# Same-engine ordering on the Vector engine in a raw-semaphore two-layer GNN kernel: row bookkeeping, first message table, hand-over to the aggregation loop

A Trainium2 kernel in raw Bass, reviewed for correctness before it was run.

## The reference

~~~python
import numpy as np
import jax
import jax.numpy as jnp
def _softmax(x, axis=-1):
    return jax.nn.softmax(x, axis=axis)
def _gelu(x):
    return jax.nn.gelu(x, approximate=True)
def _silu(x):
    return jax.nn.silu(x)
def _sigmoid(x):
    return jax.nn.sigmoid(x)
def _layernorm(x, axis=-1, eps=1e-05):
    m = jnp.mean(x, axis=axis, keepdims=True)
    v = jnp.var(x, axis=axis, keepdims=True)
    return (x - m) / jnp.sqrt(v + eps)
def _scatter_add(tgt, idx, src, axis=0):
    return tgt.at[idx].add(src)
def _segment_sum(src, seg, n):
    return jax.ops.segment_sum(src, seg, n)
kernel_name = 'mk_gnn_preln_d2_gnn_r8_c30648'
def setup_inputs(seed: int=0):
    np.random.seed(seed)
    _w = jnp.asarray
    def _rec_inputs():
        import jax
        import jax.numpy as jnp
        _gk = jax.random.key(seed)
        x = -0.0003713 + 1 * jax.random.normal(jax.random.fold_in(_gk, 1), (12500, 256), jnp.float32)
        src = jax.random.randint(jax.random.fold_in(_gk, 2), (200000,), 0, 12500, jnp.int32)
        dst = jax.random.randint(jax.random.fold_in(_gk, 3), (200000,), 0, 12500, jnp.int32)
        _o = jnp.argsort(dst, stable=True)
        src = src[_o]
        dst = dst[_o]
        return (x, src, dst)
    x, src, dst = _rec_inputs()
    def _L0_gnn_setup():
        import jax, jax.numpy as jnp
        import numpy as np
        N_NODES = 6250
        N_EDGES = 100000
        D_IN = 256
        D_H = 256
        def _gcn_conv(x, W, b, src, dst, n):
            h = x @ W
            ones = jnp.ones(src.shape[0], dtype=x.dtype)
            deg = jax.ops.segment_sum(ones, dst, num_segments=n)
            dinv = jnp.where(deg > 0, jax.lax.rsqrt(deg), 0.0)
            norm = dinv[src] * dinv[dst]
            msgs = h[src] * norm[:, None]
            out = jax.ops.segment_sum(msgs, dst, num_segments=n)
            return out + b
        key = jax.random.key(seed)
        ks = jax.random.split(key, 10)
        s = 1.0 / np.sqrt(D_H)
        x = jax.random.normal(ks[0], (N_NODES, D_IN), dtype=jnp.float32)
        edge_index = jax.random.randint(ks[1], (2, N_EDGES), 0, N_NODES, dtype=jnp.int64)
        return {'x': x, 'edge_index': edge_index, 'W_pre': jax.random.normal(ks[2], (D_IN, D_H), dtype=jnp.float32) * s, 'b_pre': jnp.zeros((D_H,), dtype=jnp.float32), 'W1': jax.random.normal(ks[3], (D_H, D_H), dtype=jnp.float32) * s, 'b1': jnp.zeros((D_H,), dtype=jnp.float32), 'W2': jax.random.normal(ks[4], (D_H, D_H), dtype=jnp.float32) * s, 'b2': jnp.zeros((D_H,), dtype=jnp.float32), 'W_post': jax.random.normal(ks[5], (D_H, D_H), dtype=jnp.float32) * s, 'b_post': jnp.zeros((D_H,), dtype=jnp.float32)}
    _L0_gnn_all = _L0_gnn_setup()
    _L0_gnn_in = {k: v for k, v in _L0_gnn_all.items() if k in ('W_pre', 'b_pre', 'W1', 'b1', 'W2', 'b2', 'W_post', 'b_post')}
    del _L0_gnn_all
    def _L1_gnn_setup():
        import jax, jax.numpy as jnp
        import numpy as np
        N, IN_CH, HEADS, OUT_CH, E = (6250, 256, 4, 64, 100000)
        key = jax.random.key(seed)
        k1, k2, k3, k4, k5 = jax.random.split(key, 5)
        x = jax.random.normal(k1, (N, IN_CH), dtype=jnp.float32)
        edge_index = jax.random.randint(k2, (2, E), 0, N, dtype=jnp.int64)
        bw = float(np.sqrt(6.0 / (IN_CH + HEADS * OUT_CH)))
        ba = float(np.sqrt(6.0 / (HEADS + OUT_CH)))
        weight = jax.random.uniform(k3, (IN_CH, HEADS * OUT_CH), jnp.float32, -bw, bw)
        attn_l = jax.random.uniform(k4, (HEADS, OUT_CH), jnp.float32, -ba, ba)
        attn_r = jax.random.uniform(k5, (HEADS, OUT_CH), jnp.float32, -ba, ba)
        return {'x': x, 'edge_index': edge_index, 'weight': weight, 'attn_l': attn_l, 'attn_r': attn_r}
    _L1_gnn_all = _L1_gnn_setup()
    _L1_gnn_in = {k: v for k, v in _L1_gnn_all.items() if k in ('weight', 'attn_l', 'attn_r')}
    del _L1_gnn_all
    return {'x': x, 'src': src, 'dst': dst, 'L0_gnn_W_pre': _L0_gnn_in['W_pre'], 'L0_gnn_b_pre': _L0_gnn_in['b_pre'], 'L0_gnn_W1': _L0_gnn_in['W1'], 'L0_gnn_b1': _L0_gnn_in['b1'], 'L0_gnn_W2': _L0_gnn_in['W2'], 'L0_gnn_b2': _L0_gnn_in['b2'], 'L0_gnn_W_post': _L0_gnn_in['W_post'], 'L0_gnn_b_post': _L0_gnn_in['b_post'], 'L1_gnn_weight': _L1_gnn_in['weight'], 'L1_gnn_attn_l': _L1_gnn_in['attn_l'], 'L1_gnn_attn_r': _L1_gnn_in['attn_r']}
def reference(x, src, dst, L0_gnn_W_pre, L0_gnn_b_pre, L0_gnn_W1, L0_gnn_b1, L0_gnn_W2, L0_gnn_b2, L0_gnn_W_post, L0_gnn_b_post, L1_gnn_weight, L1_gnn_attn_l, L1_gnn_attn_r):
    import jax
    import jax.numpy as jnp
    def _L0_gnn_ref(x, edge_index, W_pre, b_pre, W1, b1, W2, b2, W_post, b_post):
        import jax, jax.numpy as jnp
        import numpy as np
        N_NODES = 6250
        N_EDGES = 100000
        D_IN = 256
        D_H = 256
        def _gcn_conv(x, W, b, src, dst, n):
            h = x @ W
            ones = jnp.ones(src.shape[0], dtype=x.dtype)
            deg = jax.ops.segment_sum(ones, dst, num_segments=n)
            dinv = jnp.where(deg > 0, jax.lax.rsqrt(deg), 0.0)
            norm = dinv[src] * dinv[dst]
            msgs = h[src] * norm[:, None]
            out = jax.ops.segment_sum(msgs, dst, num_segments=n)
            return out + b
        n = x.shape[0]
        loops = jnp.arange(n, dtype=edge_index.dtype)
        src = jnp.concatenate([edge_index[0], loops])
        dst = jnp.concatenate([edge_index[1], loops])
        h = x @ W_pre + b_pre
        h = _gcn_conv(h, W1, b1, src, dst, n)
        h = jax.nn.relu(h)
        h = _gcn_conv(h, W2, b2, src, dst, n)
        h = jax.nn.relu(h)
        y = h @ W_post + b_post
        return y
    def _L1_gnn_ref(x, edge_index, weight, attn_l, attn_r):
        import jax, jax.numpy as jnp
        import numpy as np
        N, IN_CH, HEADS, OUT_CH, E = (6250, 256, 4, 64, 100000)
        heads, out_ch = attn_l.shape
        n = x.shape[0]
        xt = jnp.matmul(x, weight).reshape(-1, heads, out_ch)
        row, col = (edge_index[0], edge_index[1])
        alpha_l = jnp.einsum('ehd,hd->eh', xt[row], attn_l)
        alpha_r = jnp.einsum('ehd,hd->eh', xt[col], attn_r)
        alpha = jax.nn.softmax(jax.nn.leaky_relu(alpha_l + alpha_r, 0.01), axis=1)
        tmp = jnp.einsum('nh,nhd->nd', alpha[:n], xt[col[:n]])
        out = jnp.broadcast_to(tmp[:, None, :], (n, heads, out_ch))
        return out.reshape(n, heads * out_ch)
    edge_index = jnp.stack([src, dst])
    h = jnp.maximum(_layernorm(x, axis=-1), 0.0)
    x = x + _L0_gnn_ref(h, edge_index, L0_gnn_W_pre, L0_gnn_b_pre, L0_gnn_W1, L0_gnn_b1, L0_gnn_W2, L0_gnn_b2, L0_gnn_W_post, L0_gnn_b_post)
    h = jnp.maximum(_layernorm(x, axis=-1), 0.0)
    x = x + _L1_gnn_ref(h, edge_index, L1_gnn_weight, L1_gnn_attn_l, L1_gnn_attn_r)
    return x
_drawn_inputs = setup_inputs
def setup_inputs(seed=0):
    import zlib
    import numpy as np
    out = dict(_drawn_inputs(seed))
    spreads = {'L0_gnn_b_pre': (0.0, 0.1),
     'L0_gnn_b1': (0.0, 0.1),
     'L0_gnn_b2': (0.0, 0.1),
     'L0_gnn_b_post': (0.0, 0.1)}
    factors = {}
    for name, (base, spread) in spreads.items():
        noise = np.random.default_rng([zlib.crc32(name.encode()), seed]).standard_normal(out[name].shape)
        drawn = base * np.exp(spread * noise) if base else spread * noise
        out[name] = jnp.asarray(drawn.astype(out[name].dtype))
    for name, factor in factors.items():
        out[name] = (out[name] * factor).astype(out[name].dtype)
    return out
~~~

## The kernel before

This version failed with a data race:

~~~text
RaceCondition: Single-core race (core 0)
WRITE(sb_big) without proper synchronization with prior op WRITE(sb_big) which is DVE instruction #301, but this WRITE is only synchronized with DVE instructions through #299.
Prior Instruction I-53602 : DVE Memset out=[dt.float32@sb_big_set+14832:[[17200, 1], [1, 800]]] mode=Const constant=0 
Current Instruction I-53603 : DVE Memset out=[dt.float32@sb_big_set+15232:[[17200, 1], [1, 98]]] mode=Const constant=1065353216 
~~~

~~~python
from contextlib import ExitStack
from math import ceil, sqrt
from types import SimpleNamespace
import numpy as np
import concourse.bass as bass
from concourse import mybir
ALU = mybir.AluOpType
ACT = mybir.ActivationFunctionType
AX = mybir.AxisListType
F32 = mybir.dt.float32
I32 = mybir.dt.int32
BF16 = mybir.dt.bfloat16
P = 128
N = 12500
E = 200000
D = 256
NT = 98
NP = NT * P
LAST = N - (NT - 1) * P
ET = 1563
PAD_DST = 16384
K = 19
TMAX = ET - K
RING = 48
TW = D + 1
XW = D + 4
GROUP = 7
NG = NT // GROUP
OHC = 262
NOH = 6
NSEM = 16
WORK = 3900
EPS = 1e-5
SLOPE = 0.01
HW = 12
HOFF = 5
def bounds():
    lb, ub = [], []
    for j in range(NT):
        p = min(1.0, P * j / N)
        b = min(8, ceil(5.0 * sqrt(E * p * (1 - p)) / P) + 1) if j else 0
        lb.append(max(0, min(16 * j - b, TMAX)))
        ub.append(max(0, min(16 * j + b, TMAX)))
    return lb, ub
LB, UB = bounds()
class Chain:
    def __init__(self, eng, sem):
        self.eng, self.sem, self.n = eng, sem, 0
    def did(self, ins):
        ins.then_inc(self.sem, 1)
        self.n += 1
    def sync(self):
        self.eng.wait_ge(self.sem, self.n)
    def step(self, ins):
        self.did(ins)
        self.sync()
def oh_chunk(c):
    return c * OHC, min(ET, (c + 1) * OHC)
def views(c, nc):
    t = SimpleNamespace()
    def sb(name, shape, dt=F32):
        return c.enter_context(nc.sbuf_tensor("sb_" + name, shape, dt))
    def take(base, off, shape, dt=F32):
        n = int(np.prod(shape))
        words = n if dt != BF16 else (n + 1) // 2
        a = base[:, off:off + words]
        if dt != F32:
            a = a.bitcast(dt)
        if len(shape) == 2:
            a = a.rearrange("p (a b) -> p a b", b=shape[1])
        return a, off + words
    t.X = sb("X", [P, NT, D])
    big = sb("big", [P, RING * TW + 2 * K * P])
    t.srci = sb("srci", [P, ET], I32)
    t.dstf = sb("dstf", [P, ET])
    t.Wc = sb("Wc", [P, 2, D])
    t.W2 = sb("W2", [P, 2, D])
    t.Wp = sb("Wp", [P, 2, D])
    t.WG = sb("WG", [P, 2, D + 8])
    t.ident = sb("ident", [P, P])
    t.iota = sb("iota", [P, P])
    t.bW = sb("bW", [P, D])
    t.b1 = sb("b1", [P, D])
    t.b2 = sb("b2", [P, D])
    t.bp = sb("bp", [1, D])
    t.onesr = sb("onesr", [1, P])
    t.onesc = sb("onesc", [P, 1])
    t.dinv = sb("dinv", [P, NT])
    t.tj = sb("tj", [1, NT], I32)
    t.flag = sb("flag", [1, 1], I32)
    t.win = sb("win", [P, 2, K])
    t.small = sb("small", [P, 32])
    t.bpre = t.small[:, 16:18]
    work = sb("work", [P, WORK])
    t.ring, _ = take(big, 0, [RING, TW])
    t.ring3, _ = take(big, 0, [RING * TW // XW, XW])
    t.S, _ = take(big, RING * TW, [2 * K, P])
    o = 0
    t.OH = []
    for _ in range(2):
        v, o = take(big, o, [28, OHC], BF16)
        t.OH.append(v)
    t.zero, o = take(big, o, [528], BF16)
    t.Eq, o = take(big, o, [8, P])
    t.deg16, o = take(big, o, [784])
    t.cbase, o = take(big, o, [ET])
    t.WpreT, o = take(big, o, [2, D])
    t.W1, o = take(big, o, [2, D])
    assert o <= RING * TW, o
    o = RING * TW
    t.loi, o = take(big, o, [ET], I32)
    t.hii, o = take(big, o, [ET], I32)
    t.lob, o = take(big, o, [1564], BF16)
    t.hlb, o = take(big, o, [1564], BF16)
    assert o <= RING * TW + 2 * K * P, o
    o = RING * TW
    t.m = []
    for _ in range(10):
        v, o = take(big, o, [NT])
        t.m.append(v)
    t.attn, o = take(big, o, [2, D])
    t.prod, o = take(big, o, [D])
    t.bpx, o = take(big, o, [2 * P])
    t.mean, o = take(big, o, [NT])
    t.rstd, o = take(big, o, [NT])
    t.degs, o = take(big, o, [NT + 1])
    t.uns, o = take(big, o, [1])
    t.lbub, o = take(big, o, [2, NT])
    t.row, o = take(big, o, [8, 100])
    t.rowi, o = take(big, o, [100], I32)
    assert o <= RING * TW + 2 * K * P, o
    o = 0
    t.Y, o = take(work, o, [2, TW + 1])
    t.self, o = take(work, o, [2, TW])
    t.YT, o = take(work, o, [2, D])
    t.out, o = take(work, o, [2, D])
    t.U, o = take(work, o, [D])
    t.UT, o = take(work, o, [D])
    t.H, o = take(work, o, [D])
    t.HT, o = take(work, o, [D])
    t.G3, o = take(work, o, [2, D + 8])
    assert o <= WORK, o
    o = 0
    t.dsti, o = take(work, o, [ET], I32)
    t.dstn, o = take(work, o, [ET], I32)
    t.st, o = take(work, o, [NT, 6])
    assert o <= WORK, o
    o = 0
    t.dsti98, o = take(work, o, [NT], I32)
    t.al, o = take(work, o, [NT, 4])
    t.z, o = take(work, o, [GROUP, 4])
    t.z2, o = take(work, o, [GROUP, 4])
    t.zm, o = take(work, o, [GROUP, 1])
    t.tmp, o = take(work, o, [GROUP, 64])
    return t
def semaphores(c, nc):
    s = SimpleNamespace()
    names = (
        "dst dstn src cb eq cst wt w1 bias late x97 prep z chunk wait_v act pe_z hist deg16 degT degs"
        " col colc stat sqv sq dg flag wc wcc bpx bw bwc wl sd tact tdve Y agg S T TC Z U R T2 TC2 Z2"
        " X1 ve sdev rs H T3 TC3 Z3 G3c self0 self1 out0 out1 g30 g31 ex exq fin outs"
    ).split()
    for n in names:
        s.__dict__[n] = c.enter_context(nc.semaphore("s_" + n))
    s.x = [c.enter_context(nc.semaphore(f"s_x{g}")) for g in range(NG)]
    s.t1 = [c.enter_context(nc.semaphore(f"s_t1_{g}")) for g in range(6)]
    s.g = [c.enter_context(nc.semaphore(f"s_g{g}")) for g in range(NSEM)]
    s.ga = [c.enter_context(nc.semaphore(f"s_ga{g}")) for g in range(NSEM)]
    s.self = [s.self0, s.self1]
    s.out = [s.out0, s.out1]
    s.g3 = [s.g30, s.g31]
    return s
def bcast_rows(row, n):
    return row.partition_broadcast(n)
def sp_begin(sp, t, s, a):
    sp.dma_start(t.dsti, a.dstT).then_inc(s.dst, 16)
    sp.dma_start(t.cbase, bcast_rows(a.cbase, P)).then_inc(s.cb, 16)
    sp.dma_start(t.dstn, a.dstN).then_inc(s.dstn, 16)
    sp.dma_start(t.WpreT, a.W_preT.rearrange("(c p) d -> p c d", p=P)).then_inc(s.w1, 16)
    sp.dma_start(t.W1, a.W1.rearrange("(c p) d -> p c d", p=P)).then_inc(s.w1, 16)
    sp.dma_start(t.Eq[0:16], a.Eq).then_inc(s.eq, 16)
    sp.dma_start(t.ident[:, :], a.ident).then_inc(s.cst, 16)
    for g in range(NG):
        n = GROUP if g < NG - 1 else GROUP - 1
        r = g * GROUP * P
        sp.dma_start(
            t.X[:, g * GROUP:g * GROUP + n, :],
            a.x[r:r + n * P, :].rearrange("(t p) d -> p t d", p=P),
        ).then_inc(s.x[g], 16)
        if g == 1:
            sp.dma_start(t.srci[:, :], a.srcT).then_inc(s.src, 16)
            sp.dma_start(t.WG[:, :, 0:D], a.weight.rearrange("(c p) d -> p c d", p=P)).then_inc(s.wt, 16)
            sp.dma_start(t.bpre, a.bpre2).then_inc(s.wt, 16)
    sp.wait_ge(s.z, 1)
    sp.dma_start(t.X[0:LAST, NT - 1, :], a.x[(NT - 1) * P:N, :]).then_inc(s.x97, 16)
    sp.wait_ge(s.prep, 1)
    sp.dma_start(t.attn[:, 0, :], bcast_rows(a.attn_r, P)).then_inc(s.late, 16)
    sp.dma_start(t.attn[:, 1, :], bcast_rows(a.attn_l, P)).then_inc(s.late, 16)
    sp.dma_start(t.lbub[0:1], a.lbub).then_inc(s.late, 16)
    sp.dma_start(t.W2[:, :, :], a.W2.rearrange("(c p) d -> p c d", p=P)).then_inc(s.bias, 16)
    sp.dma_start(t.Wp[:, :, :], a.W_post.rearrange("(c p) d -> p c d", p=P)).then_inc(s.bias, 16)
    sp.dma_start(t.iota[:, :], bcast_rows(a.iota, P)).then_inc(s.bias, 16)
    sp.dma_start(t.b1[:, :], bcast_rows(a.b1, P)).then_inc(s.bias, 16)
    sp.dma_start(t.b2[:, :], bcast_rows(a.b2, P)).then_inc(s.bias, 16)
    sp.dma_start(t.bp[:, :], a.b_post).then_inc(s.bias, 16)
def pe_begin(pe, t, s, ps):
    pe.wait_ge(s.w1, 32)
    for m in range(2):
        for k in range(2):
            mm = pe.matmul(ps.T2[:, m * D:(m + 1) * D], t.WpreT[:, k, m * P:(m + 1) * P], t.W1[:, k, :],
                           start=(k == 0), stop=(k == 1))
    mm.then_inc(s.wc, 1)
    pe.wait_ge(s.pe_z, 1)
    pe.matmul(ps.A[0][0:16, :], t.zero[:, 0:16], t.zero[:, 16:528], start=True, stop=False, skip_group_check=True)
    pe.matmul(ps.A[1][0:16, :], t.zero[:, 0:16], t.zero[:, 16:528], start=True, stop=False, skip_group_check=True)
    for c in range(NOH):
        a, b = oh_chunk(c)
        oh = t.OH[c % 2]
        pe.wait_ge(s.chunk, c + 1)
        for e in range(a, b):
            base = e // 2
            lo = oh[:, 0:16, e - a]
            parts = []
            if base < 512:
                parts.append((0, base, min(512, base + HW), 0))
            if base + HW > 512:
                b0 = max(512, base)
                parts.append((1, b0 - 512, base + HW - 512, b0 - base))
            for bank, c0, c1, r0 in parts:
                mm = pe.matmul(ps.A[bank][0:16, c0:c1], lo, oh[:, 16 + r0:16 + r0 + c1 - c0, e - a],
                               start=False, stop=False, skip_group_check=True)
        if c < NOH - 1:
            mm.then_inc(s.hist, 1)
    pe.matmul(ps.A[0][0:16, :], t.zero[:, 0:16], t.zero[:, 16:528], start=False, stop=True, skip_group_check=True)
    pe.matmul(ps.A[1][0:16, :], t.zero[:, 0:16], t.zero[:, 16:528], start=False, stop=True,
              skip_group_check=True).then_inc(s.hist, 1)
    pe.wait_ge(s.bpx, 1)
    for k in range(2):
        mm = pe.matmul(ps.Z2[:, 0:D], t.bpx[:, k * P:(k + 1) * P], t.W1[:, k, :], start=(k == 0), stop=(k == 1))
    mm.then_inc(s.bw, 1)
    pe.wait_ge(s.eq, 16)
    pe.wait_ge(s.deg16, 2)
    d = t.deg16.rearrange("p (j q) -> p q j", q=8)
    for q in range(8):
        mm = pe.matmul(ps.T[:, 0:NT], t.Eq[0:16, q, :], d[0:16, q, :], start=(q == 0), stop=(q == 7))
    mm.then_inc(s.degT, 1)
    pe.wait_ge(s.degs, 1)
    pe.matmul(ps.Z[0:1, 0:NT + 1], t.onesc[:, :], t.degs, start=True, stop=True).then_inc(s.col, 1)
def act_begin(act, t, s, ps):
    act.wait_ge(s.wc, 1)
    act.copy(t.Wc[:, :, :].rearrange("p c d -> p (c d)"), ps.T2[:, :]).then_inc(s.wcc, 1)
    act.wait_ge(s.hist, NOH)
    cut = 512 - HOFF
    act.copy(t.deg16[0:16, 0:cut], ps.A[0][0:16, HOFF:512]).then_inc(s.deg16, 1)
    act.copy(t.deg16[0:16, cut:784], ps.A[1][0:16, 0:784 - cut]).then_inc(s.deg16, 1)
    act.wait_ge(s.bw, 1)
    act.copy(t.bW[:, :], ps.Z2[:, 0:D]).then_inc(s.bwc, 1)
    act.wait_ge(s.stat, 1)
    act.activation(t.m[3], t.m[2], ACT.Sqrt).then_inc(s.sq, 1)
def inv_sqrt(v, ch, t, x, r0, tmp, out):
    ch.step(v.reciprocal(r0, r0))
    ch.step(v.tensor_tensor(tmp, r0, r0, ALU.mult))
    ch.step(v.tensor_tensor(tmp, tmp, x, ALU.mult))
    ch.step(v.tensor_scalar(tmp, tmp, -0.5, 1.5, ALU.mult, ALU.add))
    ch.step(v.tensor_tensor(out, r0, tmp, ALU.mult))
def dve_begin(v, ch, t, s, ps):
    v.memset(t.X[:, NT - 1, :], 0.0).then_inc(s.z, 1)
    v.memset(t.zero, 0.0).then_inc(s.pe_z, 1)
    v.memset(t.onesc[:, :], 1.0)
    v.memset(t.onesr[:, :], 1.0)
    v.wait_ge(s.dst, 16)
    v.tensor_scalar(t.loi, t.dsti, 15, None, ALU.bitwise_and)
    ch.step(v.tensor_scalar(t.hii, t.dsti, 4, None, ALU.logical_shift_right))
    v.tensor_copy(t.lob[:, 0:ET], t.loi)
    v.wait_ge(s.cb, 16)
    ch.step(v.tensor_tensor(t.hlb[:, 0:ET], t.hii, t.cbase, ALU.subtract))
    for c in range(NOH):
        a, b = oh_chunk(c)
        oh = t.OH[c % 2]
        if c >= 2:
            v.wait_ge(s.hist, c - 1)
        for k in range(28):
            src, val = (t.lob, k) if k < 16 else (t.hlb, k - 16)
            ins = v.tensor_scalar(oh[:, k, 0:b - a], src[:, a:b], float(val), None, ALU.is_equal)
        ins.then_inc(s.chunk, 1)
    v.tensor_copy(t.dstf[:, :], t.dsti)
    v.wait_ge(s.dstn, 16)
    ch.step(v.tensor_tensor(t.cbase, t.dsti, t.dstn, ALU.is_gt))
    v.wait_ge(s.chunk, NOH)
    v.tensor_reduce(t.degs[:, NT:NT + 1], t.cbase, AX.X, ALU.add).then_inc(s.prep, 1)
    v.wait_ge(s.wt, 32)
    v.tensor_copy(t.bpx[:, 0:P], t.bpre[:, 0:1].to_broadcast([P, P]))
    v.tensor_copy(t.bpx[:, P:2 * P], t.bpre[:, 1:2].to_broadcast([P, P])).then_inc(s.bpx, 1)
    for j in range(NT):
        if j % GROUP == 0:
            v.wait_ge(s.x[j // GROUP], 16)
        if j == NT - 1:
            v.wait_ge(s.x97, 16)
        ins = v.bn_stats(t.st[:, j, :], t.X[:, j, :])
    ch.step(ins)
    me, mo = t.st[:, :, 1], t.st[:, :, 4]
    d, q = t.m[0], t.m[1]
    v.tensor_tensor(q, t.st[:, :, 2], t.st[:, :, 5], ALU.add)
    v.tensor_tensor(t.mean, me, mo, ALU.add)
    ch.step(v.tensor_tensor(d, me, mo, ALU.subtract))
    v.tensor_scalar(t.mean, t.mean, 0.5, None, ALU.mult)
    ch.step(v.scalar_tensor_tensor(d, d, 0.25, d, ALU.mult, ALU.mult))
    ch.step(v.scalar_tensor_tensor(q, q, 1.0 / D, d, ALU.mult, ALU.add))
    v.tensor_scalar(t.m[2], q, EPS, None, ALU.add).then_inc(s.stat, 1)
    v.wait_ge(s.late, 48)
    for w in range(2):
        for k in range(2):
            ch.step(v.tensor_tensor(t.prod, t.WG[:, k, 0:D], t.attn[:, w, :], ALU.mult))
            ch.step(v.tensor_reduce(t.WG[:, k, D + 4 * w:D + 4 * w + 4],
                                    t.prod.rearrange("p (h d) -> p h d", h=4), AX.X, ALU.add))
    v.wait_ge(s.sq, 1)
    v.wait_ge(s.stat, 1)
    inv_sqrt(v, ch, t.m[2], t.m[3], t.m[4], t.rstd)
    v.wait_ge(s.degT, 1)
    v.tensor_copy(t.degs[:, 0:NT], ps.T[:, 0:NT]).then_inc(s.degs, 1)
    cnt, R, b, q, one = (t.row[0:1, k, 0:NT] for k in range(5))
    R = t.row[0:1, 1, 0:NT + 1]
    v.memset(t.row[0:1, :, :], 0.0)
    v.memset(one, 1.0)
    v.wait_ge(s.col, 1)
    ch.step(v.tensor_copy(t.row[0:1, 0, 0:NT + 1], ps.Z[0:1, 0:NT + 1]))
    ch.step(v.tensor_tensor_scan(R[:, 1:NT + 1], one, cnt, 0.0, ALU.mult, ALU.add))
    ch.step(v.tensor_copy(t.rowi[0:1, 0:NT], R[:, 0:NT]))
    ch.step(v.tensor_scalar(t.rowi[0:1, 0:NT], t.rowi[0:1, 0:NT], 7, None, ALU.logical_shift_right))
    ch.step(v.tensor_scalar(t.tj[:, :], t.rowi[0:1, 0:NT], TMAX, None, ALU.min))
    ch.step(v.tensor_copy(q, t.tj[:, :]))
    v.tensor_tensor(b, q, t.lbub[0:1, 0, :], ALU.is_ge)
    ch.step(v.tensor_tensor(cnt, q, t.lbub[0:1, 1, :], ALU.is_le))
    v.tensor_scalar(q, q, float(P), float(P * K), ALU.mult, ALU.add)
    ch.step(v.tensor_tensor(b, b, cnt, ALU.add))
    ch.step(v.tensor_tensor(q, R[:, 1:NT + 1], q, ALU.is_le))
    ch.step(v.tensor_tensor(b, b, q, ALU.add))
    g = [t.row[0:1, 5, k:k + 1] for k in range(4)]
    ch.step(v.tensor_reduce(g[0], b, AX.X, ALU.add))
    ch.step(v.tensor_scalar(g[1], g[0], float(3 * NT), None, ALU.is_equal))
    ch.step(v.scalar_tensor_tensor(g[2], R[:, NT:NT + 1], float(E), g[1], ALU.is_equal, ALU.mult))
    ch.step(v.scalar_tensor_tensor(g[3], t.row[0:1, 0, NT:NT + 1], 0.0, g[2], ALU.is_equal, ALU.mult))
    v.tensor_copy(t.flag[:, :], g[3]).then_inc(s.flag, 1)
def inv_sqrt(v, ch, x, r, tmp, out):
    ch.step(v.reciprocal(r, r))
    ch.step(v.tensor_tensor(tmp, r, r, ALU.mult))
    ch.step(v.tensor_tensor(tmp, tmp, x, ALU.mult))
    ch.step(v.tensor_scalar(tmp, tmp, -0.5, 1.5, ALU.mult, ALU.add))
    ch.step(v.tensor_tensor(out, r, tmp, ALU.mult))
def dve_table1(v, ch, t, s):
    dg, r, sd, nb = t.m[5], t.m[6], t.m[8], t.m[9]
    ch.sync()
    v.tensor_scalar(dg, t.degs[:, 0:NT], 1.0, None, ALU.add).then_inc(s.dg, 1)
    v.wait_ge(s.sq, 2)
    v.wait_ge(s.dg, 1)
    inv_sqrt(v, ch, dg, r, t.m[7], t.dinv[:, :])
    ch.step(v.tensor_tensor(sd, t.rstd, t.dinv[:, :], ALU.mult))
    v.scalar_tensor_tensor(nb, t.mean, -1.0, sd, ALU.mult, ALU.mult).then_inc(s.sd, 1)
    for g in range(NG):
        slot = (g % 6) * GROUP
        j0 = g * GROUP
        if g >= 6:
            v.wait_ge(s.t1[g % 6], 16 * (g // 6))
        v.tensor_copy(t.ring[:, slot:slot + GROUP, D:D + 1], t.dinv[:, j0:j0 + GROUP].unsqueeze(2))
        for k in range(3, GROUP):
            j = j0 + k
            v.tensor_scalar(t.ring[:, slot + k, 0:D], t.X[:, j, :], t.mean[:, j:j + 1], 0.0, ALU.subtract, ALU.max)
        for k in range(3, GROUP):
            j = j0 + k
            if k == 3:
                ch.sync()
            ins = v.tensor_scalar(t.ring[:, slot + k, 0:D], t.ring[:, slot + k, 0:D], sd[:, j:j + 1], None, ALU.mult)
        ins.then_inc(s.tdve, 1)
def act_table1(act, t, s):
    act.wait_ge(s.dg, 1)
    act.activation(t.m[6], t.m[5], ACT.Sqrt).then_inc(s.sq, 1)
    act.wait_ge(s.sd, 1)
    sd, nb = t.m[8], t.m[9]
    for g in range(NG):
        slot = (g % 6) * GROUP
        if g >= 6:
            act.wait_ge(s.t1[g % 6], 16 * (g // 6))
        for k in range(3):
            j = g * GROUP + k
            ins = act.activation(t.ring[:, slot + k, 0:D], t.X[:, j, :], ACT.Relu,
                                 bias=nb[:, j:j + 1], scale=sd[:, j:j + 1])
        ins.then_inc(s.tact, 1)
def sp_table1(sp, t, s, a):
    for g in range(NG):
        slot = (g % 6) * GROUP
        sp.wait_ge(s.tact, g + 1)
        sp.wait_ge(s.tdve, g + 1)
        sp.dma_start(
            a.T1[g * GROUP * P:(g + 1) * GROUP * P, :].rearrange("(t p) d -> p t d", p=P),
            t.ring[:, slot:slot + GROUP, :],
        ).then_inc(s.t1[g % 6], 16)
def wait_table1(eng, s):
    for k in range(6):
        eng.wait_ge(s.t1[k], 16 * len(range(k, NG, 6)))
def gather_wait(eng, s, u):
    eng.wait_ge(s.g[u % NSEM], 16 * (u // NSEM + 1))
def gather(pool, s, u, out, table, idx):
    if u >= NSEM:
        gather_wait(pool, s, u - NSEM)
    pool.indirect_dma_start(out, None, table, bass.IndirectOffsetOnAxis(idx, 0)).then_inc(s.g[u % NSEM], 16)
def pool_conv(pool, t, s, a, c):
    if c == 0:
        pool.wait_ge(s.src, 16)
        wait_table1(pool, s)
    else:
        for b in range(2):
            pool.wait_ge(s.out[b], 16 * (NT // 2))
    table, w = (a.T1, TW) if c == 0 else (a.T2, D)
    done = 0
    for e in range(ET):
        need = sum(1 for j in range(NT) if LB[j] <= e - RING)
        if need > done:
            pool.wait_ge(s.agg, c * NT + need)
            done = need
        gather(pool, s, c * ET + e, t.ring[:, e % RING, 0:w], table, t.srci[:, e:e + 1])
def dve_onehot(v, ch, t, s, i):
    j = i % NT
    b = i % 2
    if i >= 2:
        v.wait_ge(s.agg, i - 1)
    tj = v.value_load(t.tj[0:1, j:j + 1], min_val=LB[j], max_val=UB[j])
    w = t.win[:, b, :]
    ch.step(v.tensor_scalar(w, t.dstf[:, bass.ds(tj, K)], float(-P * j), None, ALU.add))
    v.tensor_tensor(t.S[:, b * K:(b + 1) * K, :], w.unsqueeze(2).to_broadcast([P, K, P]),
                    t.iota[:, :].unsqueeze(1).to_broadcast([P, K, P]), ALU.is_equal).then_inc(s.S, 1)
def dve_sum(v, t, s, ps, i, fast):
    b = i % 2
    w = TW if i < NT else D
    v.wait_ge(s.self[b], 16 * (i // 2 + 1))
    if i >= 2:
        v.wait_ge(s.T, i - 1)
        v.wait_ge(s.U, i - 1)
    if fast:
        v.wait_ge(s.agg, i + 1)
        v.tensor_tensor(t.Y[:, b, 0:w], ps.A[b][:, 0:w], t.self[:, b, 0:w], ALU.add).then_inc(s.Y, 1)
    else:
        v.tensor_copy(t.Y[:, b, 0:w], t.self[:, b, 0:w]).then_inc(s.Y, 1)
def dve_dense(v, ch, t, s, ps, i):
    j = i % NT
    b = i % 2
    dj = t.dinv[:, j:j + 1]
    v.wait_ge(s.Z, i + 1)
    if i < NT:
        v.wait_ge(s.Y, i + 1)
        if i >= 1:
            v.wait_ge(s.R, i)
        ch.step(v.scalar_tensor_tensor(t.U, t.bW[:, :], t.Y[:, b, D:TW], ps.Z[:, 0:D], ALU.mult, ALU.add))
        v.scalar_tensor_tensor(t.U, t.U, dj, t.b1[:, :], ALU.mult, ALU.add).then_inc(s.U, 1)
        return
    n = i - NT
    if n == 0:
        v.wait_ge(s.R, NT)
    else:
        v.wait_ge(s.T2, n)
    v.scalar_tensor_tensor(t.U, ps.Z[:, 0:D], dj, t.b2[:, :], ALU.mult, ALU.add).then_inc(s.U, 1)
    v.wait_ge(s.Z2, n + 1)
    x = t.X[:, j, :]
    v.tensor_tensor(x, x, ps.Z2[:, 0:D], ALU.add).then_inc(s.X1, 1)
    v.wait_ge(s.X1, n + 1)
    ch.step(v.bn_stats(t.small[:, 0:6], x))
    ch.step(v.bn_aggr(t.small[:, 6:8], t.small[:, 0:6]))
    mean, ve, r, tmp, rs, nm = (t.small[:, k:k + 1] for k in (6, 8, 9, 10, 11, 12))
    v.tensor_scalar(ve, t.small[:, 7:8], EPS, None, ALU.add).then_inc(s.ve, 1)
    v.wait_ge(s.sdev, n + 1)
    ch.step(v.reciprocal(r, r))
    ch.step(v.scalar_tensor_tensor(tmp, r, ve, r, ALU.mult, ALU.mult))
    ch.step(v.tensor_scalar(tmp, tmp, -0.5, 1.5, ALU.mult, ALU.add))
    if n >= 1:
        v.wait_ge(s.H, n)
    ch.step(v.tensor_tensor(rs, r, tmp, ALU.mult))
    v.scalar_tensor_tensor(nm, mean, -1.0, rs, ALU.mult, ALU.mult).then_inc(s.rs, 1)
def act_dense(act, t, s, ps, i):
    b = i % 2
    j = i % NT
    act.wait_ge(s.T, i + 1)
    if i >= 2:
        act.wait_ge(s.Z, i - 1)
    act.copy(t.YT[:, b, :], ps.T[:, 0:D]).then_inc(s.TC, 1)
    if i < NT:
        act.wait_ge(s.U, i + 1)
        if i >= 2:
            act.wait_ge(s.out[b], 16 * (i // 2))
        act.activation(t.out[:, b, :], t.U, ACT.Relu, scale=t.dinv[:, j:j + 1]).then_inc(s.R, 1)
        return
    n = i - NT
    act.wait_ge(s.T2, n + 1)
    if n >= 1:
        act.wait_ge(s.Z2, n)
    act.activation(t.UT, ps.T2[:, 0:D], ACT.Relu).then_inc(s.TC2, 1)
    act.wait_ge(s.ve, n + 1)
    act.activation(t.small[:, 9:10], t.small[:, 8:9], ACT.Sqrt).then_inc(s.sdev, 1)
    act.wait_ge(s.rs, n + 1)
    if n >= 1:
        act.wait_ge(s.T3, n)
    act.activation(t.H, t.X[:, j, :], ACT.Relu, bias=t.small[:, 12:13], scale=t.small[:, 11:12]).then_inc(s.H, 1)
    act.wait_ge(s.T3, n + 1)
    if n >= 1:
        act.wait_ge(s.Z3, n)
    act.copy(t.HT, ps.T3[:, 0:D]).then_inc(s.TC3, 1)
    act.wait_ge(s.Z3, n + 1)
    if n >= 2:
        act.wait_ge(s.g3[b], 32 * (n // 2))
    act.copy(t.G3[:, b, :], ps.Z3[:, 0:D + 8]).then_inc(s.G3c, 1)
def pe_turn(pe, dst, src, ident):
    pe.transpose(dst[:, 0:P], src[:, 0:P], ident)
    return pe.transpose(dst[:, P:D], src[:, P:D], ident)
def pe_dense(pe, t, s, ps, i):
    b = i % 2
    n = i - NT
    ident = t.ident[:, :]
    def turn_sum():
        pe.wait_ge(s.Y, i + 1)
        if i >= 1:
            pe.wait_ge(s.TC, i)
        pe_turn(pe, ps.T, t.Y[:, b, :], ident).then_inc(s.T, 1)
    def weights():
        w = t.Wc if i < NT else t.W2
        pe.wait_ge(s.TC, i + 1)
        if i >= 1:
            pe.wait_ge(s.U, i)
        pe.matmul(ps.Z[:, 0:D], t.YT[:, b, 0:P], w[:, 0, :], start=True, stop=False)
        pe.matmul(ps.Z[:, 0:D], t.YT[:, b, P:D], w[:, 1, :], start=False, stop=True).then_inc(s.Z, 1)
    def turn_hidden():
        pe.wait_ge(s.U, i + 1)
        if n >= 1:
            pe.wait_ge(s.TC2, n)
        pe_turn(pe, ps.T2, t.U, ident).then_inc(s.T2, 1)
    def post():
        pe.wait_ge(s.TC2, n + 1)
        if n >= 1:
            pe.wait_ge(s.X1, n)
        pe.matmul(ps.Z2[:, 0:D], t.UT[:, 0:P], t.Wp[:, 0, :], start=True, stop=False)
        pe.matmul(ps.Z2[:, 0:D], t.UT[:, P:D], t.Wp[:, 1, :], start=False, stop=False)
        pe.matmul(ps.Z2[:, 0:D], t.onesr[:, :], t.bp[:, :], start=False, stop=True).then_inc(s.Z2, 1)
    def turn_norm():
        pe.wait_ge(s.H, n + 1)
        if n >= 1:
            pe.wait_ge(s.TC3, n)
        pe_turn(pe, ps.T3, t.H, ident).then_inc(s.T3, 1)
    def gat():
        pe.wait_ge(s.TC3, n + 1)
        if n >= 1:
            pe.wait_ge(s.G3c, n)
        pe.matmul(ps.Z3[:, 0:D + 8], t.HT[:, 0:P], t.WG[:, 0, :], start=True, stop=False)
        pe.matmul(ps.Z3[:, 0:D + 8], t.HT[:, P:D], t.WG[:, 1, :], start=False, stop=True).then_inc(s.Z3, 1)
    if i < NT:
        return {1: turn_sum, 4: weights}
    return {1: turn_sum, 4: weights, 6: turn_hidden, 9: post, 14: turn_norm, 16: gat}
def pe_sums(pe, t, s, ps, i, between):
    c, j = divmod(i, NT)
    b = i % 2
    w = TW if c == 0 else D
    tj = pe.value_load(t.tj[0:1, j:j + 1], min_val=LB[j], max_val=UB[j])
    pe.wait_ge(s.S, i + 1)
    if i >= 2:
        pe.wait_ge(s.Y, i - 1)
    seen = UB[j - 1] + K - 1 if j else -1
    for k in range(K):
        while seen < min(UB[j] + k, ET - 1):
            seen += 1
            gather_wait(pe, s, c * ET + seen)
        rhs = t.ring[:, bass.ds((tj + k) % RING, 1), 0:w].rearrange("p a d -> p (a d)")
        mm = pe.matmul(ps.A[b][:, 0:w], t.S[:, b * K + k, :], rhs, start=(k == 0), stop=(k == K - 1))
        if k in between:
            between[k]()
    mm.then_inc(s.agg, 1)
def pe_fast(pe, t, s, ps):
    pe.wait_ge(s.bias, 96)
    pe.wait_ge(s.flag, 1)
    for c in range(2):
        between = {}
        for j in range(NT):
            i = c * NT + j
            pe_sums(pe, t, s, ps, i, between)
            between = pe_dense(pe, t, s, ps, i)
        for k in sorted(between):
            between[k]()
def dve_fast(v, ch, t, s, ps):
    v.wait_ge(s.bias, 96)
    dve_onehot(v, ch, t, s, 0)
    dve_onehot(v, ch, t, s, 1)
    for i in range(2 * NT):
        dve_sum(v, t, s, ps, i, True)
        if i + 2 < 2 * NT:
            dve_onehot(v, ch, t, s, i + 2)
        dve_dense(v, ch, t, s, ps, i)
def act_all(act, t, s, ps):
    for i in range(2 * NT):
        act_dense(act, t, s, ps, i)
def sp_node_tiles(sp, t, s, a, c, table):
    w = TW if c == 0 else D
    def load(i):
        j = i % NT
        sp.dma_start(t.self[:, i % 2, 0:w], table[j * P:(j + 1) * P, :]).then_inc(s.self[i % 2], 16)
    load(c * NT)
    load(c * NT + 1)
    for i in range(c * NT, (c + 1) * NT):
        j = i % NT
        b = i % 2
        sp.wait_ge(s.Y, i + 1)
        if j + 2 < NT:
            load(i + 2)
        rows = slice(j * P, (j + 1) * P)
        if c == 0:
            sp.wait_ge(s.R, i + 1)
            sp.dma_start(a.T2[rows, :], t.out[:, b, :]).then_inc(s.out[b], 16)
        else:
            sp.wait_ge(s.G3c, j + 1)
            sp.dma_start(a.T3[rows, :], t.G3[:, b, 0:XW]).then_inc(s.g3[b], 16)
            sp.dma_start(a.AL[rows, :], t.G3[:, b, XW:XW + 4]).then_inc(s.g3[b], 16)
def pool_attention(pool, t, s, a, u0):
    for b in range(2):
        pool.wait_ge(s.g3[b], 32 * (NT // 2))
    pool.wait_ge(s.ex, 1)
    for j in range(NT):
        gather(pool, s, u0 + j, t.al[:, j, :], a.AL, t.srci[:, j:j + 1])
    for j in range(NT):
        g = j // GROUP
        if j % GROUP == 0 and g >= 6:
            pool.wait_ge(s.fin, g - 5)
        gather(pool, s, u0 + NT + j, t.ring3[:, (g % 6) * GROUP + j % GROUP, :], a.T3, t.dsti98[:, j:j + 1])
def dve_attention(v, ch, t, s, u0):
    for b in range(2):
        v.wait_ge(s.g3[b], 32 * (NT // 2))
    v.tensor_copy(t.dsti98, t.dstf[:, 0:NT]).then_inc(s.ex, 1)
    for j in range(NT):
        gather_wait(v, s, u0 + j)
    for g in range(NG):
        for j in range(g * GROUP, (g + 1) * GROUP):
            gather_wait(v, s, u0 + NT + j)
        r0 = (g % 6) * GROUP
        xt = t.ring3[:, r0:r0 + GROUP, :]
        j0 = g * GROUP
        hb = [P, GROUP, 4]
        ch.step(v.tensor_tensor(t.z, xt[:, :, D:XW], t.al[:, j0:j0 + GROUP, :], ALU.add))
        ch.step(v.scalar_tensor_tensor(t.z, t.z, SLOPE, t.z, ALU.mult, ALU.max))
        ch.step(v.tensor_reduce(t.zm, t.z, AX.X, ALU.max))
        v.tensor_tensor(t.z, t.z, t.zm.to_broadcast(hb), ALU.subtract).then_inc(s.ex, 1)
        v.wait_ge(s.exq, g + 1)
        ch.step(v.tensor_reduce(t.zm, t.z2, AX.X, ALU.add))
        ch.step(v.reciprocal(t.zm, t.zm))
        ch.step(v.tensor_tensor(t.z2, t.z2, t.zm.to_broadcast(hb), ALU.mult))
        for h in range(4):
            xh = xt[:, :, h * 64:(h + 1) * 64]
            ins = v.tensor_tensor(xh, xh, t.z2[:, :, h:h + 1].to_broadcast([P, GROUP, 64]), ALU.mult)
        ch.step(ins)
        ch.step(v.tensor_tensor(t.tmp, xt[:, :, 0:64], xt[:, :, 64:128], ALU.add))
        ch.step(v.tensor_tensor(t.tmp, t.tmp, xt[:, :, 128:192], ALU.add))
        ch.step(v.tensor_tensor(t.tmp, t.tmp, xt[:, :, 192:256], ALU.add))
        for h in range(4):
            x = t.X[:, j0:j0 + GROUP, h * 64:(h + 1) * 64]
            ins = v.tensor_tensor(x, x, t.tmp, ALU.add)
        ins.then_inc(s.fin, 1)
def act_attention(act, t, s):
    for g in range(NG):
        act.wait_ge(s.ex, g + 2)
        act.activation(t.z2, t.z, ACT.Exp).then_inc(s.exq, 1)
def sp_attention(sp, t, s, a):
    for g in range(NG):
        n = GROUP if g < NG - 1 else GROUP - 1
        r = g * GROUP * P
        sp.wait_ge(s.fin, g + 1)
        sp.dma_start(
            a.out[r:r + n * P, :].rearrange("(t p) d -> p t d", p=P),
            t.X[:, g * GROUP:g * GROUP + n, :],
        ).then_inc(s.outs, 16)
    sp.dma_start(a.out[(NT - 1) * P:N, :], t.X[0:LAST, NT - 1, :]).then_inc(s.outs, 16)
    sp.wait_ge(s.outs, 16 * (NG + 1))
def regular(eng, s, t):
    eng.wait_ge(s.flag, 1)
    return eng.value_load(t.flag[0:1, 0:1], min_val=0, max_val=1)
def program(nc, a):
    with ExitStack() as c:
        t = views(c, nc)
        s = semaphores(c, nc)
        ps = SimpleNamespace()
        bank = [c.enter_context(nc.psum_tensor(f"bank{k}", [P, 512], F32)) for k in range(8)]
        ps.A = bank[0:2]
        ps.T, ps.Z, ps.T2, ps.Z2, ps.T3, ps.Z3 = bank[2:8]
        block = c.enter_context(nc.Block())
        @block.sync
        def _(sp):
            sp_begin(sp, t, s, a)
            with sp.If(regular(sp, s, t)):
                sp_table1(sp, t, s, a)
                wait_table1(sp, s)
                sp_node_tiles(sp, t, s, a, 0, a.T1)
                for b in range(2):
                    sp.wait_ge(s.out[b], 16 * (NT // 2))
                sp_node_tiles(sp, t, s, a, 1, a.T2)
                for b in range(2):
                    sp.wait_ge(s.g3[b], 32 * (NT // 2))
                sp_attention(sp, t, s, a)
        @block.tensor
        def _(pe):
            pe_begin(pe, t, s, ps)
            with pe.If(regular(pe, s, t)):
                pe_fast(pe, t, s, ps)
        @block.scalar
        def _(act):
            act_begin(act, t, s, ps)
            with act.If(regular(act, s, t)):
                act_table1(act, t, s)
                act_all(act, t, s, ps)
                act_attention(act, t, s)
        @block.vector
        def _(v):
            ch = Chain(v, s.wait_v)
            dve_begin(v, ch, t, s, ps)
            with v.If(regular(v, s, t)):
                dve_table1(v, ch, t, s)
                dve_fast(v, ch, t, s, ps)
                dve_attention(v, ch, t, s, 2 * ET)
        @block.gpsimd
        def _(pool):
            with pool.If(regular(pool, s, t)):
                for cv in range(2):
                    pool_conv(pool, t, s, a, cv)
                pool_attention(pool, t, s, a, 2 * ET)
def layout(inputs):
    g = {k: np.asarray(v) for k, v in inputs.items()}
    dst, src = g["dst"], g["src"]
    pad = np.full(ET * P - E, PAD_DST, np.int32)
    def tiles(v):
        return np.ascontiguousarray(v.reshape(ET, P).T)
    eye = np.eye(P, dtype=np.float32)
    lo = np.arange(16)[:, None, None]
    eq = (16 * np.arange(8)[None, :, None] + lo == np.arange(P)[None, None, :]).astype(np.float32)
    w = "L0_gnn_"
    return {
        "x": g["x"],
        "srcT": tiles(np.concatenate([src, np.zeros_like(pad)])),
        "dstT": tiles(np.concatenate([dst, pad])),
        "dstN": tiles(np.concatenate([dst[1:], pad, pad[:1]])),
        "W_preT": np.ascontiguousarray(g[w + "W_pre"].T),
        "W1": g[w + "W1"],
        "W2": g[w + "W2"],
        "W_post": g[w + "W_post"],
        "weight": g["L1_gnn_weight"],
        "bpre2": np.ascontiguousarray(g[w + "b_pre"].reshape(2, P).T),
        "b1": g[w + "b1"],
        "b2": g[w + "b2"],
        "b_post": g[w + "b_post"].reshape(1, D),
        "attn_l": g["L1_gnn_attn_l"].reshape(D),
        "attn_r": g["L1_gnn_attn_r"].reshape(D),
        "ident": eye,
        "iota": np.arange(P, dtype=np.float32),
        "cbase": (np.arange(ET) // 2 - HOFF).astype(np.float32),
        "Eq": eq,
        "lbub": np.array([LB, UB], np.float32).reshape(1, 2, NT),
    }
def kernel(**inputs):
    import concourse.bacc as _bacc
    from concourse import mybir as _mybir
    from concourse.bass_utils import run_bass_kernel_spmd as _run
    nc = _bacc.Bacc("TRN2", target_bir_lowering=False, num_devices=1)
    arrays = layout(inputs)
    a = SimpleNamespace()
    for name, v in arrays.items():
        ap = nc.dram_tensor(name, v.shape, _mybir.dt.from_np(v.dtype), kind="ExternalInput").ap()
        a.__dict__[name] = ap
    a.out = nc.dram_tensor("out", (N, D), F32, kind="ExternalOutput").ap()
    for name, shape in (("T1", (NP, TW)), ("T2", (NP, D)), ("T3", (NP, XW)), ("AL", (NP, 4))):
        a.__dict__[name] = nc.dram_tensor(name, shape, F32, kind="Internal").ap()
    program(nc, a)
    r = _run(nc, [arrays], core_ids=[0])
    return r.results[0]["out"]
~~~

## The change

The kernel keeps node features in SBUF, histograms the sorted destinations into degrees, and writes a scaled message table to DRAM. It then runs two GCN convolutions as one-hot matmuls over gathered rows, and ends with an attention layer. This revision chains the two row memsets through the `wait_v` semaphore. It also makes the scaling pass of the first table wait for the subtract/max pass, and holds the one-hot writes until ScalarE has finished reading the statistics that share their memory.

~~~diff
--- before.py
+++ after.py
@@ -319,10 +319,10 @@
     v.wait_ge(s.degT, 1)
     v.tensor_copy(t.degs[:, 0:NT], ps.T[:, 0:NT]).then_inc(s.degs, 1)
     cnt, R, b, q, one = (t.row[0:1, k, 0:NT] for k in range(5))
     R = t.row[0:1, 1, 0:NT + 1]
-    v.memset(t.row[0:1, :, :], 0.0)
-    v.memset(one, 1.0)
+    ch.step(v.memset(t.row[0:1, :, :], 0.0))
+    ch.did(v.memset(one, 1.0))
     v.wait_ge(s.col, 1)
     ch.step(v.tensor_copy(t.row[0:1, 0, 0:NT + 1], ps.Z[0:1, 0:NT + 1]))
     ch.step(v.tensor_tensor_scan(R[:, 1:NT + 1], one, cnt, 0.0, ALU.mult, ALU.add))
     ch.step(v.tensor_copy(t.rowi[0:1, 0:NT], R[:, 0:NT]))
@@ -363,13 +363,13 @@
             v.wait_ge(s.t1[g % 6], 16 * (g // 6))
         v.tensor_copy(t.ring[:, slot:slot + GROUP, D:D + 1], t.dinv[:, j0:j0 + GROUP].unsqueeze(2))
         for k in range(3, GROUP):
             j = j0 + k
-            v.tensor_scalar(t.ring[:, slot + k, 0:D], t.X[:, j, :], t.mean[:, j:j + 1], 0.0, ALU.subtract, ALU.max)
+            ins = v.tensor_scalar(t.ring[:, slot + k, 0:D], t.X[:, j, :], t.mean[:, j:j + 1], 0.0,
+                                  ALU.subtract, ALU.max)
+        ch.step(ins)
         for k in range(3, GROUP):
             j = j0 + k
-            if k == 3:
-                ch.sync()
             ins = v.tensor_scalar(t.ring[:, slot + k, 0:D], t.ring[:, slot + k, 0:D], sd[:, j:j + 1], None, ALU.mult)
         ins.then_inc(s.tdve, 1)
 def act_table1(act, t, s):
     act.wait_ge(s.dg, 1)
@@ -581,8 +581,9 @@
         for k in sorted(between):
             between[k]()
 def dve_fast(v, ch, t, s, ps):
     v.wait_ge(s.bias, 96)
+    v.wait_ge(s.tact, NG)
     dve_onehot(v, ch, t, s, 0)
     dve_onehot(v, ch, t, s, 1)
     for i in range(2 * NT):
         dve_sum(v, t, s, ps, i, True)
~~~

## The check

The check is the build for the chip, then a run in the instruction-level simulator with its race detector on. The run must end, and the outputs must be finite and agree with the reference within bounds. The ways it can end:

A. it passes
B. a data race: two accesses to the same memory (SBUF, PSUM or DRAM) that nothing orders, a PSUM bank conflict among them
C. a semaphore race: a wait that different increments can meet, or an increment or clear that is not ordered with a wait and can change what the wait sees
D. deadlock or hang: instructions wait on each other for ever, whether the build finds the cycle, the simulator stops, or the run times out
E. NaN or inf turns up in an output or on the way
F. wrong values: finite, but they differ from the reference by more than the check allows
G. a read of memory that was never written or still holds another tile's data, or an access out of bounds
H. the build refuses the kernel: no space, an operand or instruction that the hardware rules do not allow, or a check of the builder such as low-precision accumulation
I. the chip stops the program with an error

## The review, before the run

**The reported race.** `ch.step(v.memset(t.row...))` orders the wide memset before `ch.did(v.memset(one, 1.0))`. The later `ch.step(v.tensor_copy(t.row[0:1, 0, ...]))` waits for a count that includes both, so the scan sees `one` complete. Closed.

**Row arithmetic.** Every dependent pair after that has a `ch.step` between. `cnt` covers columns 0..97, so the unsorted count in column 98 survives until `g[3]`. The last window is 1544·128 + 2432 = 200064 ≥ 200000. The window bounds leave about 4.6 sigma or more, so the flag should be 1.

**Table 1.** `ch.step(ins)` now follows the four subtract/max writes, and the in-place multiplies come after it. Slot reuse waits `s.t1[g % 6] >= 16*(g//6)`. The final counts are 3,3,2,2,2,2 DMAs, matching `wait_table1`. The aliases under the ring (OH, Eq, deg16, W1) are closed by DVE's waits on `s.col` and `s.sq`. The dinv column and ScalarE's `0:D` writes interleave but share no bytes.

**S over the statistics.** S starts at word 12336, over `m`, `mean` and `rstd`. ScalarE reads `sd` and `nb` there, and `v.wait_ge(s.tact, NG)` now covers that. DVE's own reads are covered by the step on `win`. Closed.

**Ring and gathers.** There is one outstanding gather per semaphore, and PE waits for each edge tile up to `UB[j]+k`. Overwriting slot e−48 waits for every tile with `LB[j] <= e-48`. Tile j would block itself only if UB−LB ≥ 30, and the most is 16, so there is no cycle. Convolution 1 starts after both `s.out` totals of 16·49.

**PSUM.**
- `A[b]` is freed by Y.
- `T` is freed by TC, and `Z` by U.
- `T2` is freed by TC2, and `Z2` by X1.
- `T3` is freed by TC3, and `Z3` by G3c.
- First uses after the prologue are covered by deg16, degs, flag and TC.

**Work buffers.** Y waits on T and U, YT on Z, out on `s.out`, G3 on 32 per tile, and self loads on Y. The attention aliases come after all `s.g3`. Counts on `ex`, `exq` and `fin` match over 14 groups.

**DMA inputs, one by one.**
- dst, cb, dstn, w1 (32), eq, x, x97, wt (32), late (48), bias (96) and src all have a waiter.
- `t.ident` does not. It is loaded by `sp.dma_start(t.ident[:, :], a.ident).then_inc(s.cst, 16)`, and no engine ever waits on `s.cst`.
- Its reader is `pe.transpose(dst[:, 0:P], src[:, 0:P], ident)`, first run as `turn_sum` of tile 0 at k=1 of tile 1.
- At its start `pe_fast` waits `s.bias` 96 and `s.flag`, and neither is raised by the identity DMA.
- The run before this change stopped ahead of that transpose, so the old result says nothing about it.

The data will have landed long before, so values would be right; what is missing is a semaphore edge. The only counterargument is queue order. W2, counted in `s.bias`, is a later 128-partition DMA on the same SP queue. The Trainium skill's DMA page says each engine's semaphore increment lands after that engine's earlier writes. It also says the completion semaphore is the ordering an author has, and that sharing a queue is no substitute. A detector that tracks each DMA through its own semaphore will report this read. One that treats the queue as FIFO will not.

**Numerics.** Counts exact, one Newton step after Sqrt. The pad rows of X are zero, so variance plus EPS stays positive. The algebra (`Wc`, `bW` times the dinv sum, alpha_l and alpha_r columns) matches the reference.

**Least trusted place:** PE's read of `t.ident`, with `s.cst` incremented and never awaited.

A 27%, B 59%, C 3%, D 3%, E 1%, F 3%, G 2%, H 1%, I 1%

Forecast: B.

## The result

The version passed the check.

## Why

The run ended with outputs inside the bounds and no race report, so it got past the point where the earlier run stopped. Only the first edit below has an earlier run behind it. The other two edits were not run with a part left out.

**Row memsets.** The earlier run reported DVE writing `[1, 98]` at 15232 inside `[1, 800]` at 14832. Those are `one` (row 4 of `t.row`, 400 words in) and the wide memset. The message says the second write was "only synchronized with DVE instructions through #299", so program order between these two DVE writes does not count for the detector. `ch.step(v.memset(t.row[0:1, :, :], 0.0))` now puts a wait between them. The step on the copy of `ps.Z` then comes after `one`, so the scan reads finished bytes.

**Table 1.** The old `ch.sync()` at `k == 3` waited for a count that had already been reached, because none of the four subtract/max instructions incremented the chain. It therefore ordered nothing before the in-place multiply. `ch.step(ins)` attaches the increment to the last of the four. Being satisfied by that instruction, the wait covers the three before it as well.

**S over the statistics.** S slot 0 occupies words 12336 to 14767. `m[8]` (`sd`) and `m[9]` (`nb`) lie at 13120 to 13315, inside it, and ScalarE reads both in every group. Without `v.wait_ge(s.tact, NG)`, DVE's strongest link to ScalarE is its last ring wait. At g=13 it waits for `s.t1[1] >= 32`, the store of group 7, and that store needed `tact` 8. ScalarE's groups 8 to 13 would then be unordered against the one-hot writes. The value 14 covers all of them. DVE's own last reads of `mean` and `sd` are covered by the step on `win`.

**Inputs and constants with an unused semaphore.** `s.cst`, `s.wcc` and `s.bwc` are incremented and never awaited.
- `t.Wc` is ordered for PE because ScalarE's `deg16` increments come after that copy and PE waits `s.deg16` at 2.
- `t.bW` is ordered for DVE because the Sqrt that raises `s.sq` comes after that copy.
- `t.ident` has the weakest link. PE waits `s.bias` at 96, the full total of six DMAs issued from SP after the identity load. It also waits `s.flag`, which DVE raises after waiting for the X loads, issued from SP after the identity load too. The detector accepted the read.

Moving `pe.wait_ge(s.bias, 96)` past the first transpose would leave the link through `s.flag`; neither is a wait on the identity DMA's own semaphore.

**Reuse and counts.** Each gather semaphore has one gather outstanding, because `gather` waits for `u - NSEM`. Ring slots are released by `agg` against `LB[j] <= e - RING`. The widest window is 16 against the 30 that would block a tile on itself. `s.out` totals 16·49 per buffer and `s.g3` totals 32·49, as the waits expect.

**Values.** The call `inv_sqrt(v, ch, t.m[2], ...)` matches the later of two definitions with that name; the first is dead. The pad rows of X are zeroed before the 84 real rows arrive.

**Not settled.** No message shows why the identity read was accepted: the detector may treat DMAs of one queue as completing in order, or use another rule. No run isolates the second or third edit. If the degree check gives flag 0, no output is written at all; that path was not run.

## On a chip

By the Trainium skill's page "DMA: Bandwidth & Descriptors", completion is not FIFO per issuing engine, but each SDMA engine's semaphore increment lands after that engine's earlier writes. By the code and that page's rule for the engine count, `t.W2` covers 128 partitions and so uses all 16 engines, so `s.bias` at 96 should also cover `t.ident` on a chip. No chip run is shown, so this and the speed of the kernel stay open.

## The review in hindsight

The review forecast B and missed. The step that went wrong is "what is missing is a semaphore edge". It assumed that only the identity DMA's own semaphore can order its data, and judged it likelier that the detector works that way.

Three things could have been checked before any run. The earlier message counts synchronization as a position, "through #299", which suggests a wait covers everything up to a point in a stream. `s.wcc` and `s.bwc` are also never awaited. `Wc` and `bW` are ordered by later increments of ScalarE, so a similar pattern, on a compute engine and not on a DMA queue, was already in use, and the review did not mention it. Last, the review named W2 as a later 128-partition DMA and cited the rule on increments landing after earlier writes, but set both aside as an argument from queue order. By that page W2 uses all 16 engines, so its full count does cover the identity.

The warning it leaned on, that a shared queue is no substitute, is about a dependent DMA issued without a wait on the first one's semaphore. Here PE does wait, though on a later DMA's semaphore. The review stated the alternative, that queue order would save the read, and gave passing 27%. Its tracing of the three edits, the ring and the PSUM banks fits the pass.

## What to carry to other kernels

In hand-synchronized code, give overlapping accesses of the Vector engine an explicit increment and wait, or an explicit drain between them; the earlier run shows that there program order alone is reported as a race. A wait orders the instruction that raised the count and what is already ordered before it, so for compute check that the producer itself, a later datapath instruction on its engine, or a drain behind it (an increment on a nop that merely trails it is no completion signal) carries the increment. When a semaphore is never awaited, look for a later increment on the same stream that the reader does await before calling it a race. For DMAs, count the engines: by the skill's DMA page, a later transfer on one engine says nothing about an earlier one's other fifteen. In new code, wait on the DMA's own semaphore before reading its data.
